# A change to a kernel

A Trainium2 kernel in raw Bass. Each change is traced through the code before it is run; then its result is given, and at the end why.

## The inputs

From the reference program:

~~~python
kernel_name = 'mk_adaln_d1_jaxref_r8_2c10f5'
~~~

The reference program's inputs, by name, type and shape:

~~~text
L0_attn_hidden_states: float32 [16, 256, 128]
L0_attn_Wq: float32 [256, 128]
L0_attn_Wk: float32 [256, 128]
L0_attn_Wv: float32 [128, 128]
L0_attn_Wo: float32 [128, 128]
L0_ffn_Ws: float32 [128, 8]
L0_ffn_bs: float32 [8]
L0_ffn_W1: float32 [8, 128, 512]
L0_ffn_b1: float32 [8, 512]
L0_ffn_W2: float32 [8, 512, 128]
L0_ffn_b2: float32 [8, 128]
L0_c: float32 [16, 128]
L0_wmod: float32 [128, 768]
~~~

## The kernel

This version passes the check below. Parts that the changes do not touch are left out, as marked.

~~~python
import concourse.bass as bass
from concourse import mybir
from contextlib import ExitStack
def adaln_block_kernel(
    nc: bass.Bass,
    x: bass.AP,
    wqk: bass.AP,
    wv: bass.AP,
    wo: bass.AP,
    ws: bass.AP,
    bs: bass.AP,
    w1: bass.AP,
    b1: bass.AP,
    w2: bass.AP,
    b2: bass.AP,
    c: bass.AP,
    wmod: bass.AP,
    out: bass.AP,
):
# ... lines 20 to 24 left out
    ALU = mybir.AluOpType
    ACT = mybir.ActivationFunctionType
    AX = mybir.AxisListType
    P = 128
    NTOK, D = x.shape
    NB = c.shape[0]
    SEQ = NTOK // NB
    NT = NTOK // P
    HD = 8
    PAIRS = D // HD // 2
    FD = 16
    UT = 4
    UTOK = UT * P
    UNITS = NT // UT
    BK = 64
    NE = ws.shape[1]
    F = w1.shape[2]
    FC = F // P
    CAP = NTOK // NE
    CT = CAP // P
    EPS_LN = 1e-5
    EPS_DEN = 2e-12
    ROW = 2 * D + NE
    NC = 8
    NXG = 5
    NOB = 3
    PIECES = [(e, 0, CT) for e in range(NE - 1)] + [(NE - 1, 0, 2), (NE - 1, 2, CT)]
    LATE = NXG + 1
    NACT = 1024
    SHIFTS = [27, 24, 21, 18, 15, 12, 9, 6, 3, 0]
    COL0, COL3, COL1 = 0, 256, 320
# ... lines 56 to 62 stand in the diff
            return ctx.enter_context(nc.sbuf_tensor(name, shape, dt))
        def sem(name):
            return ctx.enter_context(nc.semaphore(name))
        xall = sb("xall", [P, NT, D], fp32)
        b1_sb = sb("b1_sb", [P, NE, FC], fp32)
        b2_sb = sb("b2_sb", [P, NE, D], fp32)
        bs_sb = sb("bs_sb", [P, NE], fp32)
        ws_sb = sb("ws_sb", [P, NE], fp32)
        wqk_sb = sb("wqk_sb", [P, 4, P], fp32)
        wv_sb = sb("wv_sb", [P, 2, PAIRS * HD], fp32)
        wo_sb = sb("wo_sb", [P, D], fp32)
# ... lines 74 to 80 stand in the diff
        ca_t = sb("ca_t", [P, NB], fp32)
        sa_t = sb("sa_t", [P, NB], fp32)
        c_t = sb("c_t", [P, NB], fp32)
        stats1 = sb("stats1", [P, UT, 6], fp32)
        mom1 = [sb(f"mom1_{p}", [P, UT, 2], fp32) for p in range(2)]
        vare1 = sb("vare1", [P, UT], fp32)
        rstd1 = [sb(f"rstd1_{p}", [P, UT], fp32) for p in range(2)]
        xn1 = sb("xn1", [P, UT, D], fp32)
        h_t = sb("h_t", [P, UTOK], fp32)
        area = sb("area", [P, 4, 16, UTOK], bf16)
        area_f = area[:, :, :, :].rearrange("p a h t -> p (a h t)").bitcast(fp32)
        HALF = 2 * 16 * UTOK // 2
        q_sb = [[area_f[:, (2 * p + g) * UTOK:(2 * p + g + 1) * UTOK] for g in range(2)] for p in range(2)]
        k_bd = [[area_f[:, 4 * UTOK + (2 * p + g) * 2 * UTOK:4 * UTOK + (2 * p + g + 1) * 2 * UTOK]
                 .rearrange("p (b a k) -> p b a k", b=UTOK // BK, a=2) for g in range(2)] for p in range(2)]
        wmod_sb = area_f[:, HALF:HALF + 6 * D]
        taken = [HALF + 6 * D]
        def small(n):
            at = taken[0]
            taken[0] += n * D
            v = area_f[0:NB, at:at + n * D]
            return v if n == 1 else v.rearrange("b (n d) -> b n d", n=n)
        c_sb, c_exp, c_den, c_sig, c_silu = (small(1) for _ in range(5))
        mod_sb, g_sign, g_mag, modout = small(6), small(2), small(2), small(4)
        iota_i = area_f[:, taken[0]:taken[0] + CT + CAP].bitcast(i32)
        own2 = area_f[:, taken[0] + CT + CAP:taken[0] + CT + CAP + P].rearrange("p (h e c) -> p h e c", h=2, e=NE)
        area_b = area[:, :, :, :].rearrange("p a h t -> p (a h t)")
        p_all = area_f[:, 0:NTOK // 2]
        p_odd = area_f[:, NTOK // 2:NTOK // 2 + NACT]
        pr_rep = area_f[:, NTOK:NTOK + NTOK // 2].rearrange("p (t e c) -> p t e c", t=NT, e=NE)
        hits = area_b[:, 4 * NTOK - NTOK // 2:4 * NTOK]
        signs = area_b[:, 3 * NTOK:3 * NTOK + NACT]
        xg = [area_f[:, HALF + n * CT * ROW:HALF + (n + 1) * CT * ROW].rearrange("p (j r) -> p j r", j=CT)
              for n in range(NXG - 1)]
        xg.append(area_f[:, 0:CT * ROW].rearrange("p (j r) -> p j r", j=CT))
        at = HALF + (NXG - 1) * CT * ROW
        g_sb = area_f[:, at:at + FC * CAP].rearrange("p (k s) -> p k s", k=FC)
        at += FC * CAP
        x_t = [area_f[:, at + n * CAP:at + (n + 1) * CAP] for n in range(2)]
        at += 2 * CAP
        o_b = area_f[:, at:at + CT * D].rearrange("p (j d) -> p j d", j=CT)
# ... lines 122 to 130 left out
        xc1 = sb("xc1", [P, UT, D], fp32)
        row_i = sb("row_i", [P, 1], i32)
        eps_at = sb("eps_at", [P, 2], fp32)
        y_t = [sb(f"y_t{b}", [P, SEQ // 32, 2, 32], fp32) for b in range(2)]
        y_s = sb("y_s", [P, 2 * SEQ // 32, 32], fp32)
        rec = sb("rec", [P, 2 * SEQ // 32, 2], fp32)
        y_n = sb("y_n", [P, 2 * SEQ // 32, 2, HD], fp32)
        y_d = [sb(f"y_d{b}", [P, SEQ], fp32) for b in range(2)]
        gated = sb("gated", [P, 2, D], fp32)
        x1 = [sb(f"x1_{b}", [P, 2, D], fp32) for b in range(2)]
# ... lines 141 to 144 left out
        xn2 = sb("xn2", [P, 2, D], fp32)
        h2c = sb("h2c", [P, 2, D], fp32)
        h2 = [sb(f"h2_{b}", [P, 2, D], fp32) for b in range(2)]
        y_n2 = y_n[:, :, :, :].rearrange("p g a d -> p (g a d)").rearrange("p (t d) -> p t d", t=2)
        h2_t = sb("h2_t", [P, SEQ], fp32)
# ... lines 150 to 156 left out
        pr_te = sb("pr_te", [P, NT, NE], fp32)
# ... lines 158 to 171 left out
        blk32 = sb("blk32", [P, P], bf16)
        before32 = sb("before32", [P, P], bf16)
        upto = sb("upto", [P, P], bf16)
        after = sb("after", [P, P], bf16)
        slot = sb("slot", [P, CT], fp32)
        slot_i = sb("slot_i", [P, CAP], mybir.dt.int16)
        pick = sb("pick", [P, 2, 4, 2 * NT + 1], bf16)
        pick_t = sb("pick_t", [P, 4, P], bf16)
        n_tile = sb("n_tile", [P, 4], bf16)
        first = sb("first", [P, 4], fp32)
        begun = sb("begun", [P, 4, CAP], bf16)
        low = sb("low", [P, 2, CT, P], bf16)
        inside = sb("inside", [P, NE, CT], fp32)
        tok_i = sb("tok_i", [P, NE, CT], i32)
        idx = sb("idx", [P, NE, CT], i32)
        o_sb = [sb(f"o_sb{n}", [P, CT, D], fp32) for n in range(NOB)]
        ps = ctx.enter_context(nc.psum_tensor("ps", [P, 8, 512], fp32))
        B_F2, B_PV, B_FR, B_PO = 4, 5, 6, 7
        T_BANK = 0
        SLOT_BANK = [6, 0, 1, 2, 3, 7, 4, 5]
        s_x = sem("x_loaded")
        s_x1t = sem("second_unit_loaded")
        s_wa = sem("projection_weights_loaded")
        s_wb = sem("output_weights_loaded")
        s_wf = sem("ffn_weights_loaded")
        s_c = sem("cond_loaded")
        s_k0 = sem("consts_zeroed")
        s_const = sem("consts_ready")
        s_vz = sem("v_zeroed")
        s_vinit = sem("v_ones_ready")
# ... lines 202 to 208 stand in the diff
        s_ve1 = sem("ln1_var_eps")
        s_rs1 = sem("ln1_rstd")
        s_xn1 = sem("xn1_ready")
        s_htp = sem("h_t_psum")
        s_ht = sem("h_t_ready")
        s_qp = sem("q_psum")
        s_kp = sem("k_psum")
        s_q = sem("q_ready")
        s_k = [sem(f"k_ready{g}") for g in range(2)]
        s_fill = sem("filler_zeroed")
        s_hi = sem("head_index")
        s_hm = sem("head_masks")
        s_vp = sem("v_psum")
        s_v = sem("v_ready")
        s_scp = sem("scores_psum")
        s_sq = sem("squared")
        s_mk = sem("masked")
        s_pv = sem("pv_done")
        s_cs = sem("csum_ready")
        s_yt = sem("y_t_ready")
        s_ys = sem("y_token_blocks")
        s_rec = sem("rec_ready")
        s_yn = sem("y_normalised")
        s_yd = sem("y_d_ready")
        s_at = sem("attn_psum")
        s_ga = sem("gated_ready")
        s_x1 = sem("x1_ready")
        s_x1o = [sem(f"x1_stored{b}") for b in range(2)]
        s_st2 = sem("ln2_stats")
        s_mo2 = sem("ln2_moments")
# ... lines 239 to 260 left out
        s_pte = sem("probs_by_token")
        s_pro = sem("probs_stored")
# ... lines 263 to 284 left out
        s_in = sem("inside_ready")
        s_tok = sem("token_ready")
        s_idx = sem("index_ready")
        s_in0 = sem("first_column_inside")
        s_tok0 = sem("first_column_token")
        s_idx0 = sem("first_column_index")
        s_xg = [sem(f"gathered{n}") for n in range(NXG)]
        s_xh = [sem(f"last_rows{n}") for n in range(2)]
        s_xtp = sem("x_t_psum")
        s_xt = sem("x_t_ready")
# ... lines 295 to 302 left out
            if isinstance(v, int) and v <= 0:
                return
            eng.wait_ge(s, v)
        def units(eng, unit):
            unit(0, 0, True, False)
            unit(1, 1, False, False)
            with eng.Fori(0, (UNITS - 4) // 2) as it:
                for par in (0, 1):
                    unit(it * 2 + (2 + par), par, False, False)
            unit(UNITS - 2, 0, False, False)
            unit(UNITS - 1, 1, False, True)
        s_turn = sem("turn")
        def alone(eng):
            eng.sem_inc(s_turn, 1)
        block = ctx.enter_context(nc.Block(no_gpsimd_drain=True))
        @block.sync
        def _(eng):
            eng.dma_start(c_sb[:, :], c).then_inc(s_c, 16)
            for bb in range(2):
                eng.sem_inc(s_x1o[bb], 16)
                eng.sem_inc(s_h2o[bb], 16)
            xv = x.rearrange("(t p) d -> p t d", p=P)
            eng.dma_start(wmod_sb, wmod).then_inc(s_mod[10], 16)
            eng.dma_start(wqk_sb[:, :, :], wqk.rearrange("p (g m) -> p g m", g=4)).then_inc(s_wa, 16)
            eng.dma_start(wv_sb[:, :, :], wv.rearrange("p (a m) -> p a m", a=2)).then_inc(s_wa, 16)
            eng.dma_start(xall[:, UT:2 * UT, :], xv[:, UT:2 * UT, :]).then_inc(s_x1t, 16)
            eng.dma_start(wo_sb[:, :], wo).then_inc(s_wb, 16)
            eng.dma_start(ws_sb[:, :], ws).then_inc(s_wb, 16)
            eng.dma_start(bs_sb[:, :], bs.unsqueeze(0).broadcast_to([P, NE])).then_inc(s_wb, 16)
            eng.wait_ge(s_x, 16)
            for n in range(NX - 1):
# ... lines 334 to 343 stand in the diff
            def store_x1(v, bb, last=False):
                if last:
                    eng.wait_ge(s_x1l, 1)
                else:
                    eng.wait_ge(s_x1, 2 * v + bb + 2)
                eng.dma_start(out[bass.ds((v * 2 + bb) * SEQ, SEQ), :].rearrange("(t p) d -> p t d", p=P),
                              x1[bb][:, :, :]).then_inc(s_x1o[bb], 16)
            def store_h2(v, bb, last=False):
                if last:
                    eng.wait_ge(s_h2l, 1)
                else:
# ... lines 355 to 375 stand in the diff
            eng.sem_inc(s_h2c, 1)
            nc.gpsimd.iota(head_i[:, :], pattern=[[0, 1]], base=0, channel_multiplier=1).then_inc(s_hi, 1)
            nc.gpsimd.memset(ident[:, :], 0.0).then_inc(s_k0, 1)
            nc.gpsimd.memset(ones_f[:, :], 1.0)
            nc.gpsimd.memset(mask[:, :, :], 1.0).then_inc(s_k0, 1)
            for p in range(2):
                nc.gpsimd.memset(wgt[p][:, :, 0, SEQ:SEQ + 3], 1.0)
                nc.gpsimd.memset(wgt[p][:, :, 1, SEQ:SEQ + 1], 0.0)
                nc.gpsimd.memset(wgt[p][:, :, 1, SEQ + 1:SEQ + 3], 1.0)
                nc.gpsimd.memset(wgt2[p][:, :, :, 2 * BK:2 * BK + 2], 0.0)
                nc.gpsimd.memset(wgt2[p][:, :, :, 2 * BK + 2:2 * BK + 3], 1.0)
            eng.wait_ge(s_k0, 2)
            nc.gpsimd.affine_select(out=ident[:, :], in_=ident[:, :], compare_op=ALU.not_equal, fill=1.0,
                                    base=0, pattern=[[-1, P]], channel_multiplier=1)
            nc.gpsimd.affine_select(out=mask[:, :, :], in_=mask[:, :, :], compare_op=ALU.is_ge, fill=0.0, base=0,
                                    pattern=[[0, 2], [1, BK]], channel_multiplier=-1)
            nc.gpsimd.memset(half_neg[:, :], -0.5).then_inc(s_const, 1)
            eng.dma_start(b1_sb[:, :, :], b1.rearrange("p (e k) -> p e k", e=NE)).then_inc(s_bias, 16)
            eng.dma_start(b2_sb[:, :, :].rearrange("p e d -> p (e d)"),
                          b2.rearrange("e d -> (e d)").unsqueeze(0).broadcast_to([P, NE * D])).then_inc(s_bias, 16)
            def routing_constants():
                nc.gpsimd.memset(own2[:, :, :, :], 1.0)
                nc.gpsimd.memset(blk32[:, :], 1.0)
                nc.gpsimd.memset(upto[:, :], 1.0)
                nc.gpsimd.memset(after[:, :], 1.0)
                nc.gpsimd.memset(sel[:, :], 0.0)
                nc.gpsimd.memset(pick[:, :, :, 0:1], 0.0)
                nc.gpsimd.memset(pick_t[:, :, P - 1:P], 1.0).then_inc(s_cb, 1)
                eng.wait_ge(s_cb, 1)
                nc.gpsimd.affine_select(out=own2[:, :, :, :], in_=own2[:, :, :, :], compare_op=ALU.is_ge, fill=0.0,
# ... lines 406 to 442 left out
                rstd(2 * v + bb, s_mo2, s_ve2, s_rs2, mom2, vare2[:, :], rstd2[:, :])
            def residual_add(v, bb):
                eng.wait_ge(s_x1o[bb], 16 * v + 16)
                eng.wait_ge(s_ga, 2 * v + bb + 1)
                t0 = v * UT + 2 * bb
                nc.gpsimd.tensor_tensor(x1[bb][:, :, :], gated[:, :, :], xall[:, bass.ds(t0, 2), :], ALU.add)\
                    .then_inc(s_x1, 1)
            def modulate2(v, bb):
                eng.wait_ge(s_h2o[bb], 16 * v + 16)
                n = 2 * v + bb
                eng.wait_ge(s_xn2, n + 1)
                b = v * 2 + bb
                nc.gpsimd.tensor_tensor(h2c[:, :, :], xn2[:, :, :],
                                        cb_sb[:, bass.ds(b, 1), :].broadcast_to([P, 2, D]), ALU.mult).then_inc(s_h2c, 1)
                eng.wait_ge(s_h2c, n + 2)
                nc.gpsimd.tensor_tensor(h2[bb][:, :, :], h2c[:, :, :],
                                        sb_sb[:, bass.ds(b, 1), :].broadcast_to([P, 2, D]), ALU.add).then_inc(s_h2, 1)
            def normalise1(u, par):
                eng.wait_ge(s_rs1, u + 1)
                wait(eng, s_htp, u)
                per_token = lambda t: t.unsqueeze(2).broadcast_to([P, UT, D])
                nc.gpsimd.tensor_tensor(xc1[:, :, :], xall[:, bass.ds(u * UT, UT), :], per_token(mom1[par][:, :, 0]),
                                        ALU.subtract).then_inc(s_xc1, 1)
                eng.wait_ge(s_xc1, u)
                k = nc.gpsimd.tensor_tensor(xn1[:, :, :], xc1[:, :, :], per_token(rstd1[par][:, :]), ALU.mult)
                k.then_inc(s_xn1, 1)
            rstd1_of(0, 0)
            rstd1_of(1, 1)
            def unit(u, par, first, last):
                v = u - 1
# ... lines 473 to 480 stand in the diff
                if not first:
                    residual_add(v, 0)
                    rstd2_of(v, 0)
                    residual_add(v, 1)
                    modulate2(v, 0)
                    rstd2_of(v, 1)
                    modulate2(v, 1)
                if not (isinstance(u, int) and u >= UNITS - 2):
                    rstd1_of(u + 2, par)
            units(eng, unit)
            v = UNITS - 1
            residual_add(v, 0)
# ... lines 493 to 508 stand in the diff
                       .then_inc(s_xh[j // 2] if e == NE - 1 else s_xg[e % NXG], 16)
            def scatter(e):
                if e:
                    eng.wait_ge(s_sc, 16 * CT * e)
                for j in range(CT):
                    eng.wait_ge(s_o, CT * e + j + 1)
                    eng.indirect_dma_start(out=out[:, :],
# ... lines 516 to 525 stand in the diff
            for e in range(1, NXG):
                gather(e)
            scatter(0)
            gather(5, 0, 2)
            scatter(1)
            gather(5, 2, 4)
            scatter(2)
            gather(6, 0, 2)
            scatter(3)
            gather(6, 2, 4)
            scatter(4)
            gather(7, 0, 2)
            scatter(5)
            gather(7, 2, 4)
            scatter(6)
            scatter(7)
            eng.wait_ge(s_sc, 16 * CT * NE)
        @block.scalar
        def _(eng):
            eng.dma_start(xall[:, 0:UT, :], x.rearrange("(t p) d -> p t d", p=P)[:, 0:UT, :]).then_inc(s_x, 16)
            eng.wait_ge(s_c, 16)
            nc.scalar.activation(c_exp[:, :], c_sb[:, :], ACT.Exp, scale=-1.0).then_inc(s_mod[0], 1)
            eng.wait_ge(s_const, 1)
            for p in range(2):
                k = nc.scalar.activation(v_bd[p][:, :, :, :].rearrange("p j r d -> p (j r d)")
                                         .rearrange("p (a b) -> p a b", b=P),
                                         ones_f[:, :].unsqueeze(1).broadcast_to([P, 16, P]), ACT.Copy, scale=0.0)
            k.then_inc(s_vz, 1)
            def q_copy(u, g, par):
                eng.wait_ge(s_qp, 2 * u + g + 1)
                nc.scalar.activation(q_sb[par][g], ps[:, B_FR if g else B_F2, :], ACT.Copy).then_inc(s_q, 1)
# ... lines 557 to 563 left out
            def modulate1(u):
                eng.wait_ge(s_htp, u + 1)
                for bb in range(2):
                    b = u * 2 + bb
                    k = nc.scalar.activation(h_t[:, bb * SEQ:(bb + 1) * SEQ], ps[:, B_FR, bb * SEQ:(bb + 1) * SEQ],
                                             ACT.Identity, scale=ca_t[:, bass.ds(b, 1)], bias=sa_t[:, bass.ds(b, 1)])
# ... lines 570 to 590 left out
            def h2_copy(v, bb, bank=B_PO):
                eng.wait_ge(s_h2p, 2 * v + bb + 1)
                nc.scalar.activation(h2_t[:, :], ps[:, bank, 0:SEQ], ACT.Copy).then_inc(s_h2t, 1)
            eng.wait_ge(s_mod[11], 1)
# ... lines 595 to 601 left out
                if not first and not (isinstance(u, int) and u == 1):
                    h2_copy(v - 1, 1)
                square(u, 0, 0, 0)
                square(u, 0, 0, 1)
                q_copy(u, 1, par)
                square(u, 0, 1, 0)
                square(u, 0, 1, 1)
                if not last:
                    modulate1(u + 1)
                square2(u, 1)
                square(u, 1, 0, 0)
                square(u, 1, 0, 1)
                if not first:
                    h2_copy(v, 0)
                if not last:
                    q_copy(u + 1, 0, 1 - par)
                    k_copy(u + 1, 1 - par)
                square(u, 1, 1, 0)
                square(u, 1, 1, 1)
                if not last:
                    v_copies(u + 1, 1 - par)
            units(eng, unit)
            h2_copy(UNITS - 2, 1)
            h2_copy(UNITS - 1, 0)
            h2_copy(UNITS - 1, 1, T_BANK)
            eng.wait_ge(s_cb, 2)
            eng.wait_ge(s_sh, 1)
            nc.scalar.activation(ex[:, :, :], sh[:, :, :], ACT.Exp).then_inc(s_ex, 1)
            eng.wait_ge(s_pr, 1)
            nc.scalar.activation(pr_rep[:, NT // 2:NT, :, :],
# ... lines 632 to 637 stand in the diff
            for n in range(len(SHIFTS) - 1):
                eng.wait_ge(s_podd, 2)
                eng.wait_ge(s_bs, n + 2)
                with nc.allow_low_precision(reason="whole numbers up to 2048 are exact in float16"):
                    nc.scalar.activation(signs, p_odd, ACT.Sign, scale=-1.0, bias=base[:, 1:2].bitcast(fp32),
                                         accum_out=cnt_s[:, :]).then_inc(s_cns, 1)
                if n < 2:
                    nc.scalar.activation(p_all[:, 512 * n:512 * n + 512], ps[:, n, :], ACT.Copy).then_inc(s_pex, 1)
            eng.wait_ge(s_nt, 1)
            nc.scalar.activation(pick_t[:, :, 0:P - 1], ps[:, 2, :].rearrange("p (g q) -> p g q", g=4)[:, :, 0:P - 1],
                                 ACT.Copy).then_inc(s_pkt, 1)
            eng.wait_ge(s_bias, 32)
            for n, (e, j0, j1) in enumerate(PIECES):
                for k in range(FC):
                    eng.wait_ge(s_h1, FC * n + k + 1)
                    nc.scalar.activation(g_sb[:, k, j0 * P:j1 * P], ps[:, k, j0 * P:j1 * P], ACT.Gelu_apprx_tanh,
                                         bias=b1_sb[:, e, k:k + 1]).then_inc(s_g, 1)
        @block.vector
        def _(eng):
            eng.sem_inc(s_lg, 1)
            nc.vector.memset(begun[:, 0, :], 0.0).then_inc(s_fill, 1)
            eng.wait_ge(s_mod[0], 1)
            nc.vector.tensor_scalar(c_den[:, :], c_exp[:, :], 1.0, None, ALU.add).then_inc(s_mod[1], 1)
            eng.wait_ge(s_mod[1], 1)
            nc.vector.reciprocal(c_sig[:, :], c_den[:, :]).then_inc(s_mod[2], 1)
            eng.wait_ge(s_mod[2], 1)
            nc.vector.tensor_tensor(c_silu[:, :], c_sb[:, :], c_sig[:, :], ALU.mult).then_inc(s_mod[3], 1)
            def moments1(n, par):
                wait(eng, s_mo1, n)
                for t in range(UT):
                    k = nc.vector.bn_stats(stats1[:, t, :],
                                           xall[:, bass.ds(n * UT + t, 1), :].rearrange("p o d -> p (o d)"))
# ... lines 670 to 683 left out
            def mask_first(u, qd, bb):
                eng.wait_ge(s_sq, 6 * u + 3 * qd + bb + 2)
                w = wgt[bb]
                m2 = mask[:, :, :].rearrange("p a q -> p (a q)").unsqueeze(1).broadcast_to([P, 4, 2 * BK])
                m1 = mask[:, 0:1, :].broadcast_to([P, 4, BK])
# ... lines 689 to 692 left out
            def mask_2(u, qd):
                eng.wait_ge(s_sq, 6 * u + 3 * qd + 1)
                d = wgt2[qd][:, :, :, 0:BK].rearrange("p c b q -> p (c b) q")
                nc.vector.scalar_tensor_tensor(d, d, 1.0, mask[:, 0:1, :].broadcast_to([P, 8, BK]), ALU.add, ALU.mult)\
                    .then_inc(s_mk, 1)
            def y_out(Q, bb, qd):
                eng.wait_ge(s_pv, Q + 1)
                nc.vector.tensor_scalar(csum[:, 1:4], ps[:, B_PV, SEQ:SEQ + 3], csum[:, 0:1], None, ALU.add).then_inc(s_cs, 1)
                eng.wait_ge(s_cs, Q + 1)
                nc.vector.tensor_tensor(y_t[bb][:, :, qd, :].rearrange("p (i s) k -> p i s k", s=2),
                                        ps[:, B_PV, 0:SEQ].rearrange("p (i s k) -> p i s k", s=2, k=32),
                                        csum[:, :].unsqueeze(2).unsqueeze(3).broadcast_to([P, 4, 2, 32]), ALU.add)\
                    .then_inc(s_yt, 1)
            def y_norm(v, bb):
# ... lines 707 to 713 left out
                nc.vector.tensor_tensor(y_n[:, :, :, :],
                                        y_s[:, :, 0:2 * HD + 2].rearrange("p g (a d) -> p g a d", a=2)[:, :, :, 0:HD],
                                        rec[:, :, :].unsqueeze(3).broadcast_to([P, 2 * SEQ // 32, 2, HD]), ALU.mult)\
# ... lines 717 to 720 left out
            def gate(v, bb, bank=B_PO):
                eng.wait_ge(s_at, 2 * v + bb + 1)
                eng.wait_ge(s_x1, 2 * v + bb + 1)
                nc.vector.tensor_tensor(gated[:, :, :], ps[:, bank, SEQ:2 * SEQ].rearrange("p (t d) -> p t d", t=2),
                                        ga_sb[:, bass.ds(v * 2 + bb, 1), :].broadcast_to([P, 2, D]), ALU.mult)\
# ... lines 726 to 753 left out
            def last_modulate(v):
# ... lines 755 to 757 left out
                nc.vector.tensor_tensor(y_n2, xn2[:, :, :], cb_sb[:, b:b + 1, :].broadcast_to([P, 2, D]), ALU.mult)\
                    .then_inc(s_h2cl, 1)
                eng.wait_ge(s_h2cl, 1)
                nc.vector.tensor_tensor(h2[1][:, :, :], y_n2, sb_sb[:, b:b + 1, :].broadcast_to([P, 2, D]), ALU.add)\
                    .then_inc(s_h2l, 1)
            def logits(v, bb, bank=B_PO):
                eng.wait_ge(s_lgp, 2 * v + bb + 1)
                nc.vector.tensor_tensor(lg[:, :, bass.ds(v * UT + 2 * bb, 2)],
                                        ps[:, bank, SEQ:SEQ + 2 * NE].rearrange("p (t e) -> p e t", t=2),
                                        bs_sb[:, :].unsqueeze(2).broadcast_to([P, NE, 2]), ALU.add).then_inc(s_lg, 1)
            eng.wait_ge(s_mod[4], 1)
            nc.vector.tensor_copy(c_t[:, :], ps[:, 0, 0:NB]).then_inc(s_mod[5], 1)
            eng.wait_ge(s_x, 16)
            moments1(0, 0)
            eng.wait_ge(s_mod[6], 1)
            nc.vector.tensor_scalar(ca_t[:, :], ps[:, 0, NB:2 * NB], 1.0, None, ALU.add)
            nc.vector.tensor_copy(sa_t[:, :], ps[:, 0, 2 * NB:3 * NB]).then_inc(s_mod[11], 1)
# ... lines 775 to 806 left out
            def mod_rows():
                eng.wait_ge(s_mod[12], 1)
                nc.vector.tensor_copy(mod_sb[:, :, :].rearrange("b n d -> b (n d)")[:, 0:512], ps[0:NB, B_PO, :])
                nc.vector.tensor_copy(mod_sb[:, :, :].rearrange("b n d -> b (n d)")[:, 512:768], ps[0:NB, B_PV, 0:256])\
                    .then_inc(s_mod[7], 1)
            def gates():
                eng.wait_ge(s_mod[7], 1)
                g = mod_sb[:, 2:6:3, :]
                nc.vector.tensor_scalar(g_sign[:, :, :], g, 0.0, 2.0, ALU.is_ge, ALU.mult)
                nc.vector.scalar_tensor_tensor(g_mag[:, :, :], g, -1.0, g, ALU.mult, ALU.max).then_inc(s_mod[8], 1)
                eng.wait_ge(s_mod[8], 1)
                nc.vector.tensor_scalar(g_mag[:, :, :], g_mag[:, :, :], 0.25, None, ALU.max).then_inc(s_mod[8], 1)
                eng.wait_ge(s_mod[8], 2)
                nc.vector.scalar_tensor_tensor(modout[:, 0:4:3, :], g_sign[:, :, :], 1.0, g_mag[:, :, :],
                                               ALU.subtract, ALU.mult)
                nc.vector.tensor_scalar(modout[:, 1, :], mod_sb[:, 4, :], 1.0, None, ALU.add)
                nc.vector.tensor_copy(modout[:, 2, :], mod_sb[:, 3, :]).then_inc(s_mod[9], 1)
            def unit(u, par, first, last):
# ... lines 825 to 834 left out
                if first:
                    mod_rows()
# ... lines 837 to 860 left out
                if not (isinstance(u, int) and u >= UNITS - 2):
# ... lines 862 to 871 left out
            v = UNITS - 1
# ... lines 873 to 892 left out
            eng.wait_ge(s_lg, 2 * UNITS + 1)
            link(nc.vector.tensor_reduce(mx[:, :], lg[:, :, :].rearrange("p e t -> p t e"), AX.X, ALU.max))
            nc.vector.tensor_tensor(sh[:, :, :], lg[:, :, :], mx[:, :].unsqueeze(1).broadcast_to([P, NE, NT]),
# ... lines 896 to 899 left out
            nc.vector.tensor_tensor(pr[:, :, :], ex[:, :, :], rsm[:, :].unsqueeze(1).broadcast_to([P, NE, NT]),
# ... lines 901 to 905 left out
            nc.vector.tensor_copy(pr_rep[:, 0:NT // 2, :, :],
                                  pr[:, :, 0:NT // 2].rearrange("p e t -> p t e").unsqueeze(3)
                                  .broadcast_to([P, NT // 2, NE, NC])).then_inc(s_rep[0], 1)
# ... lines 909 to 913 left out
            for n, shift in enumerate(SHIFTS):
# ... lines 915 to 919 left out
                with nc.allow_low_precision(reason="whole numbers up to 2048 are exact in float16"):
# ... lines 921 to 927 left out
                elif not last:
# ... lines 929 to 934 left out
                if summed:
                    eng.wait_ge(s_nb, n + 1)
                    nc.vector.scalar_tensor_tensor(base[:, :], steps_up[:, :].broadcast_to([P, 2]), 2.0 ** shift,
# ... lines 938 to 940 left out
                    .then_inc(s_dl, 1)
                eng.wait_ge(s_dl, n - sum(t >= 9 for t in SHIFTS) + 1)
                if last:
                    nc.vector.tensor_tensor(base[:, 0:1], base[:, 0:1], delta[:, :], ALU.bitwise_or).then_inc(s_bs, 1)
                else:
                    nc.vector.tensor_tensor(base[:, :], next_base[:, :], delta[:, :].broadcast_to([P, 2]),
                                            ALU.bitwise_or).then_inc(s_bs, 1)
            eng.wait_ge(s_bs, len(SHIFTS) + 2)
            nc.vector.tensor_scalar(thr_sel[:, :], sel[:, :], base[:, 0:1].bitcast(fp32), None, ALU.mult)\
                .then_inc(s_ts, 1)
            eng.wait_ge(s_thp, 1)
            for h in range(2):
                thr_b = ps[:, 4, 64 + 4 * h:68 + 4 * h].unsqueeze(2).broadcast_to([P, 4, NT])
                nc.vector.tensor_tensor(pick[:, h, :, 1:NT + 1], pr[:, 4 * h:4 * h + 4, :], thr_b, ALU.is_gt)
                k = nc.vector.tensor_tensor(pick[:, h, :, NT + 1:2 * NT + 1], pr[:, 4 * h:4 * h + 4, :], thr_b, ALU.is_equal)
            k.then_inc(s_pick, 1)
            eng.wait_ge(s_ptk, 1)
            nc.vector.tensor_copy(n_tile[:, :], ps[:, 2, P - 1:512:P]).then_inc(s_nt, 1)
            eng.wait_ge(s_fp, 1)
            nc.vector.tensor_copy(first[:, :], ps[:, 3, 0:4]).then_inc(s_first, 1)
            eng.wait_ge(s_first, 1)
            for h in range(2):
                for a in range(2):
                    g = 2 * a + h
                    k = nc.vector.tensor_scalar(begun[:, g, :], slot_i[:, :], first[:, g:g + 1], None, ALU.is_ge)
                k.then_inc(s_beg, 1)
            def count_inside(e, j0=0, j1=CT):
                eng.wait_ge(s_sl, e // 4 + 1)
                for j in range(j0, j1):
                    k = nc.vector.tensor_scalar(low[:, e % 2, j, 0:P - 1], ps[:, SLOT_BANK[e], j * P:(j + 1) * P - 1],
# ... lines 971 to 976 stand in the diff
                                           ALU.mult, ALU.add).then_inc(s_tok0, 1)
            count_inside(0, 1, CT)
            eng.wait_ge(s_tok0, 1)
            nc.vector.tensor_scalar(idx[:, 0, 0:1], tok_i[:, 0, 0:1], NTOK - 1, None, ALU.bitwise_and).then_inc(s_idx0, 1)
            for e in range(NE):
                eng.wait_ge(s_in, e + 1)
                j0 = 0 if e else 1
                nc.vector.scalar_tensor_tensor(tok_i[:, e, j0:], ps[:, SLOT_BANK[e], (j0 + 1) * P - 1:512:P], float(P),
                                               inside[:, e, j0:], ALU.mult, ALU.add).then_inc(s_tok, 1)
                if 0 < e < NE - 1:
                    count_inside(e + 1)
                eng.wait_ge(s_tok, e + 1)
# ... lines 989 to 1000 stand in the diff
                if e >= NOB:
                    eng.wait_ge(s_sc, 16 * CT * (e - NOB + 1))
                g = xg[e % NXG]
                for j in range(j0, j1):
                    c = CT * e + j
                    eng.wait_ge(s_op, c + 1)
                    if e:
                        eng.wait_ge(s_o, c - CT + 1)
                    nc.vector.tensor_tensor(o_b[:, j, :], ps[:, 4 + j % 2, j * P:(j + 1) * P], b2_sb[:, e, :], ALU.add)\
                        .then_inc(s_ob, 1)
                    eng.wait_ge(s_ob, c + 1)
                    nc.vector.scalar_tensor_tensor(o_sb[e % NOB][:, j, :], o_b[:, j, :],
                                                   g[:, j, 2 * D + e:2 * D + e + 1], g[:, j, D:2 * D],
                                                   ALU.mult, ALU.mult).then_inc(s_o, 1)
                if LATE <= n + 1 < len(PIECES):
                    x_copy(n + 1)
        @block.tensor
        def _(eng):
            mm = nc.tensor.matmul
            tr = nc.tensor.transpose
            def to_h_t(u):
                eng.wait_ge(s_xn1, u + 1)
                wait(eng, s_q, 2 * u)
                for t in range(UT):
                    k = tr(ps[:, B_FR, t * P:(t + 1) * P], xn1[:, t, :], ident[:, :])
                k.then_inc(s_htp, 1)
            def project_q(u, g):
                eng.wait_ge(s_ht, u + 1)
                if g:
                    eng.wait_ge(s_k[0], u + 1)
# ... lines 1031 to 1047 left out
            def score(par, qd, bb, key, cc, col):
                t0 = bb * SEQ
                r = slice(2 * FD * cc, 2 * FD * cc + 2 * FD)
                return mm(ps[:, cc, col:col + SEQ - key * BK],
                          k_bd[par][qd][r, 4 * bb + key, :, :].rearrange("p a k -> p (a k)"),
                          q_sb[par][qd][r, t0 + key * BK:t0 + SEQ], start=True, stop=True)
# ... lines 1054 to 1067 left out
            def weighted(u, par, qd, bb):
# ... lines 1069 to 1071 left out
                blocks = [wgt[bb][:, :, 0, 0:SEQ + 3], wgt[bb][:, :, 1, BK:SEQ + 3],
                          wgt2[qd][:, :, bb, 0:2 * BK + 3], wgt[bb][:, :, 1, 0:BK]]
                for j in range(4):
                    for cc in range(4):
                        k = mm(ps[32 * cc:32 * cc + 32, B_PV, j * BK:SEQ + (3 if j < 3 else 0)],
# ... lines 1077 to 1079 left out
            def project_out(v, bb, bank=B_PO):
# ... lines 1081 to 1083 left out
                elif bank == B_PO:
                    eng.wait_ge(s_ga, 2 * v + 1)
                for t in range(2):
                    k = mm(ps[:, bank, SEQ + t * P:SEQ + (t + 1) * P], y_d[bb][:, t * P:(t + 1) * P], wo_sb[:, :],
# ... lines 1088 to 1101 left out
            def route(v, bb, bank=B_PO):
                eng.wait_ge(s_h2t, 2 * v + bb + 1)
                for t in range(2):
                    k = mm(ps[:, bank, SEQ + t * NE:SEQ + (t + 1) * NE], h2_t[:, t * P:(t + 1) * P], ws_sb[:, :],
# ... lines 1106 to 1113 left out
            eng.wait_ge(s_mod[3], 1)
            tr(ps[:, 0, 0:NB], c_silu[:, :], ident[0:NB, 0:NB]).then_inc(s_mod[4], 1)
            eng.wait_ge(s_mod[5], 1)
            eng.wait_ge(s_mod[10], 16)
            mm(ps[:, 0, NB:2 * NB], wmod_sb[:, D:2 * D], c_t[:, :], start=True, stop=True)
            mm(ps[:, 0, 2 * NB:3 * NB], wmod_sb[:, 0:D], c_t[:, :], start=True, stop=True).then_inc(s_mod[6], 1)
# ... lines 1120 to 1126 left out
            eng.wait_ge(s_mod[11], 1)
            def unit(u, par, first, last):
# ... lines 1129 to 1133 left out
                if first:
                    mm(ps[0:NB, B_PO, :], c_t[:, :], wmod_sb[:, 0:512], start=True, stop=True)
                    mm(ps[0:NB, B_PV, 0:256], c_t[:, :], wmod_sb[:, 512:768], start=True, stop=True).then_inc(s_mod[12], 1)
# ... lines 1137 to 1147 left out
                if first:
                    eng.wait_ge(s_mod[7], 1)
# ... lines 1150 to 1170 left out
            v = UNITS - 1
# ... lines 1172 to 1175 left out
            eng.wait_ge(s_sq, 6 * UNITS)
# ... lines 1177 to 1190 left out
            for n in range(len(SHIFTS)):
                last = n == len(SHIFTS) - 1
                if not last:
                    eng.wait_ge(s_cns, n + 1)
                    mm(ps[:, 4, 0:NE * NC], cnt_s[:, 0:1].broadcast_to([P, P]), fold_s[:, :], start=True, stop=False)
                eng.wait_ge(s_cnt, n + 1)
                mm(ps[:, 4, 0:NE * NC], cnt[:, 0:1].broadcast_to([P, P]), fold[:, :], start=last, stop=True)                    .then_inc(s_tot, 1)
# ... lines 1198 to 1215 left out
                        for q in range(4):
                            g = 2 * a + h
                            k = mm(ps[:, SLOT_BANK[4 * h + q], j * P:(j + 1) * P],
                                   begun[32 * q:32 * q + 32, g, j * P:(j + 1) * P],
                                   pick_t[32 * q:32 * q + 32, g, :], start=(a == 0), stop=(a == 1))
                k.then_inc(s_sl, 1)
            eng.wait_ge(s_wf, 16 * (1 + NE))
            def to_x_t(n):
                e, j0, j1 = PIECES[n]
                if e == NE - 1:
                    eng.wait_ge(s_xh[j0 // 2], 32)
                else:
                    eng.wait_ge(s_xg[e % NXG], 16 * CT * (e // NXG + 1))
                if n == 1:
                    eng.wait_ge(s_idx, 6)
                if n >= 2:
                    eng.wait_ge(s_xt, n - 1)
                for j in range(j0, j1):
                    k = tr(ps[:, 6 + n % 2, j * P:(j + 1) * P], xg[e % NXG][:, j, 0:D], ident[:, :])
                k.then_inc(s_xtp, 1)
            to_x_t(0)
            for n, (e, j0, j1) in enumerate(PIECES):
                eng.wait_ge(s_xt, n + 1)
                for k in range(FC):
                    if n:
                        eng.wait_ge(s_g, FC * (n - 1) + k + 1)
                    else:
                        eng.wait_ge(s_idx, k + 2)
                    mm(ps[:, k, j0 * P:j1 * P], w1_sb[:, e, k * P:(k + 1) * P], x_t[n % 2][:, j0 * P:j1 * P],
                       start=True, stop=True).then_inc(s_h1, 1)
                if n + 1 < LATE:
                    to_x_t(n + 1)
                eng.wait_ge(s_g, FC * n + FC)
                if n < 2:
                    eng.wait_ge(s_idx, 7 + n)
                for j in range(j0, j1):
                    if CT * e + j >= 2:
                        eng.wait_ge(s_ob, CT * e + j - 1)
                    for k in range(FC):
                        last = mm(ps[:, 4 + j % 2, j * P:(j + 1) * P], g_sb[:, k, j * P:(j + 1) * P], w2_sb[:, e, k, :],
                                  start=(k == 0), stop=(k == FC - 1))
                    last.then_inc(s_op, 1)
                if LATE <= n + 1 < len(PIECES):
                    to_x_t(n + 1)
def kernel(L0_attn_hidden_states, L0_attn_Wq, L0_attn_Wk, L0_attn_Wv, L0_attn_Wo, L0_ffn_Ws, L0_ffn_bs, L0_ffn_W1,
           L0_ffn_b1, L0_ffn_W2, L0_ffn_b2, L0_c, L0_wmod):
    import numpy as np
    import concourse.bacc as bacc
    from concourse import mybir as _mybir
    from concourse.bass_utils import run_bass_kernel_spmd
    a = np.asarray
    nb, seq, d = L0_attn_hidden_states.shape
    heads, fd, hd, p = 16, 16, 8, 128
    feat = lambda w: a(w).reshape(2, 1, p, d).transpose(3, 0, 1, 2)
    wqk = np.concatenate([feat(L0_attn_Wq), feat(L0_attn_Wk)], axis=2).reshape(d, 4 * p)
    wv = a(L0_attn_Wv).reshape(heads // 2, 2, hd, d).transpose(3, 1, 0, 2).reshape(d, d)
    wo = a(L0_attn_Wo).T.reshape(2, 4, 2 * hd, d).transpose(1, 0, 2, 3).reshape(d, d)
    ne, _, f = L0_ffn_W1.shape
    b1 = a(L0_ffn_b1).reshape(ne, f // p, p).transpose(2, 0, 1).reshape(p, ne * (f // p))
    ins = {
        "x": a(L0_attn_hidden_states).reshape(nb * seq, d), "wqk": wqk, "wv": wv, "wo": wo,
        "ws": a(L0_ffn_Ws), "bs": a(L0_ffn_bs), "w1": a(L0_ffn_W1), "b1": b1, "w2": a(L0_ffn_W2), "b2": a(L0_ffn_b2),
        "c": a(L0_c), "wmod": a(L0_wmod),
    }
    nc = bacc.Bacc("TRN2", target_bir_lowering=False, num_devices=1)
    arrays, args = {}, []
    for name, v in ins.items():
        v = np.ascontiguousarray(v)
        arrays[f"in_{name}"] = v
        args.append(nc.dram_tensor(f"in_{name}", v.shape, _mybir.dt.from_np(v.dtype), kind="ExternalInput").ap())
    args.append(nc.dram_tensor("out_y", (nb * seq, d), _mybir.dt.float32, kind="ExternalOutput").ap())
# ... lines 1287 to 1289 left out
~~~

## The check

Each version is built for the chip and then run in the instruction-level simulator with its race detector on. The run must end, and the outputs must be finite and agree with the reference within bounds. A version can fail by a data race, a semaphore race, a deadlock, NaN or inf, wrong values, a read of memory that it has not written, or a refusal by the build. The simulator fills memory that was never written with NaN and refuses most reads of bytes that still belong to an earlier tile.

## Change 1, to the kernel above

~~~diff
--- before.py
+++ after.py
@@ -56,7 +56,7 @@
     WH = 260
     W2 = 132
     rows = nc.dram_tensor("token_rows", (NTOK, ROW), fp32).ap()
-    modrow = nc.dram_tensor("mod_rows", (3, NB * D), fp32).ap()
+    modrow = nc.dram_tensor("mod_rows", (4, NB * D), fp32).ap()
     ctx = ExitStack()
     with ctx:
         def sb(name, shape, dt):
@@ -74,7 +74,6 @@
         ident = sb("ident", [P, P], fp32)
         ones_f = sb("ones_f", [P, P], fp32)
         mask = sb("mask", [P, 2, BK], fp32)
-        gb_mod = sb("gb_mod", [NB, D], fp32)
         half_neg = sb("half_neg", [P, UT], fp32)
         modb = sb("modb", [P, 3, NB, D], fp32)
         ga_sb, cb_sb, sb_sb = (modb[:, n, :, :] for n in range(3))
@@ -202,7 +201,6 @@
         s_mod = [sem(f"mod_step{n}") for n in range(13)]
         s_modst = sem("mod_rows_stored")
         s_bc = sem("mod_broadcast")
-        s_gbk = sem("gb_kept")
         s_gbrow = sem("gb_rows_stored")
         s_st1 = sem("ln1_stats")
         s_mo1 = sem("ln1_moments")
@@ -334,10 +332,10 @@
                 t0, t1 = (2 * UT + k * (NT - 2 * UT) // (NX - 1) for k in (n, n + 1))
                 eng.dma_start(xall[:, t0:t1, :], xv[:, t0:t1, :]).then_inc(s_x, 16)
             eng.wait_ge(s_mod[9], 1)
-            for n in range(3):
+            for n in range(4):
                 eng.dma_start(modrow[n, :].rearrange("(b d) -> b d", b=NB), modout[:, n, :])\
                    .then_inc(s_modst, 16)
-            eng.wait_ge(s_modst, 48)
+            eng.wait_ge(s_modst, 64)
             for n, t in enumerate((ga_sb, cb_sb, sb_sb)):
                 eng.dma_start(t[:, :, :].rearrange("p b d -> p (b d)"),
                               modrow[n, :].unsqueeze(0).broadcast_to([P, NB * D])).then_inc(s_bc, 16)
@@ -355,21 +353,26 @@
                     eng.wait_ge(s_h2, 2 * v + bb + 1)
                 eng.dma_start(rows[bass.ds((v * 2 + bb) * SEQ, SEQ), 0:D].rearrange("(t p) d -> p t d", p=P),
                               h2[bb][:, :, :]).then_inc(s_h2o[bb], 16)
+            def store_gate(v, bb):
+                b = v * 2 + bb
+                eng.dma_start(rows[bass.ds(b * SEQ, SEQ), D:2 * D],
+                              modrow[3, bass.ds(b * D, D)].unsqueeze(0).broadcast_to([SEQ, D])).then_inc(s_gbrow, 16)
             def unit(u, par, first, last):
                 if not first:
                     for bb in range(2):
                         store_x1(u - 1, bb)
                         store_h2(u - 1, bb)
+                    for bb in range(2):
+                        store_gate(u - 1, bb)
             units(eng, unit)
+            for bb in range(2):
+                store_gate(UNITS - 1, bb)
             for bb in range(2):
                 store_x1(UNITS - 1, bb, bb == 1)
                 store_h2(UNITS - 1, bb, bb == 1)
             eng.dma_start(w1_sb, w1.rearrange("e p f -> p e f")).then_inc(s_wf, 16)
             for e in range(NE):
                 eng.dma_start(w2_sb[:, e, :, :], w2[e, :, :].rearrange("(k p) d -> p k d", p=P)).then_inc(s_wf, 16)
-            eng.wait_ge(s_pte, 1)
-            with nc.allow_non_contiguous_dma(reason="eight probabilities a token"):
-                eng.dma_start(rows[:, 2 * D:ROW].rearrange("(t p) e -> p t e", p=P), pr_te[:, :, :]).then_inc(s_pro, 16)
         @block.gpsimd
         def _(eng):
             eng.sem_inc(s_x1, 1)
@@ -473,8 +476,6 @@
                 if not last:
                     normalise1(u + 1, 1 - par)
                 if first:
-                    eng.wait_ge(s_mod[9], 1)
-                    nc.gpsimd.tensor_copy(gb_mod[:, :], modout[:, 3, :]).then_inc(s_gbk, 1)
                     routing_constants()
                     eng.wait_ge(s_bc, 48)
                     eng.wait_ge(s_x, 16 * NX)
@@ -493,16 +494,11 @@
             rstd2_of(v, 0)
             modulate2(v, 0)
             rstd2_of(v, 1)
-            eng.wait_ge(s_gbk, 1)
-            eng.dma_start(rows[:, D:2 * D].rearrange("(b n) d -> b n d", b=NB),
-                          gb_mod[:, :].unsqueeze(1).broadcast_to([NB, SEQ, D])).then_inc(s_gbrow, 16)
             def gather(e, j0=0, j1=CT):
                 if j0 == 0 and e >= NXG:
                     eng.wait_ge(s_o, CT * (e - NXG + 1))
                 for j in range(j0, j1):
-                    if e == 0 and j == 0:
-                        eng.wait_ge(s_idx0, 1)
-                    elif j == j0:
+                    if j == j0 and (e or j):
                         eng.wait_ge(s_idx, e + 1)
                     eng.indirect_dma_start(out=xg[e % NXG][:, j, :], out_offset=None, in_=rows[:, :],
                                            in_offset=bass.IndirectOffsetOnAxis(ap=idx[:, e, j:j + 1].bitcast(u32), axis=0))\
@@ -516,10 +512,11 @@
                                            out_offset=bass.IndirectOffsetOnAxis(ap=idx[:, e, j:j + 1].bitcast(u32), axis=0),
                                            in_=o_sb[e % NOB][:, j, :], in_offset=None, compute_op=ALU.add)\
                        .then_inc(s_sc, 16)
+            eng.wait_ge(s_idx0, 1)
             for bb in range(2):
                 eng.wait_ge(s_x1o[bb], 16 * UNITS + 16)
                 eng.wait_ge(s_h2o[bb], 16 * UNITS + 16)
-            eng.wait_ge(s_gbrow, 16)
+            eng.wait_ge(s_gbrow, 16 * 2 * UNITS)
             eng.wait_ge(s_pro, 16)
             gather(0, 0, 1)
             gather(0, 1, CT)
@@ -632,6 +629,9 @@
                                  pr[:, :, NT // 2:NT].rearrange("p e t -> p t e").unsqueeze(3)
                                  .broadcast_to([P, NT // 2, NE, NC]), ACT.Copy).then_inc(s_rep[1], 1)
             nc.scalar.activation(pr_te[:, :, :].rearrange("p t e -> p e t"), pr[:, :, :], ACT.Copy).then_inc(s_pte, 1)
+            eng.wait_ge(s_pte, 1)
+            with nc.allow_non_contiguous_dma(reason="eight probabilities a token"):
+                eng.dma_start(rows[:, 2 * D:ROW].rearrange("(t p) e -> p t e", p=P), pr_te[:, :, :]).then_inc(s_pro, 16)
             for n in range(2, 4):
                 eng.wait_ge(s_ptp, n + 1)
                 nc.scalar.activation(p_all[:, 512 * n:512 * n + 512], ps[:, n, :], ACT.Copy).then_inc(s_pall, 1)
@@ -971,6 +971,10 @@
                                                 slot[:, j:j + 1], -float(P), ALU.is_le, ALU.add,
                                                 accum_out=inside[:, e, j:j + 1])
                 k.then_inc(s_in0 if j1 == 1 else s_in, 1)
+            def x_copy(n):
+                e, j0, j1 = PIECES[n]
+                eng.wait_ge(s_xtp, n + 1)
+                nc.vector.tensor_copy(x_t[n % 2][:, j0 * P:j1 * P], ps[:, 6 + n % 2, j0 * P:j1 * P]).then_inc(s_xt, 1)
             count_inside(0, 0, 1)
             eng.wait_ge(s_in0, 1)
             nc.vector.scalar_tensor_tensor(tok_i[:, 0, 0:1], ps[:, SLOT_BANK[0], P - 1:P], float(P), inside[:, 0, 0:1],
@@ -989,12 +993,9 @@
                 nc.vector.tensor_scalar(idx[:, e, j0:], tok_i[:, e, j0:], NTOK - 1, None, ALU.bitwise_and).then_inc(s_idx, 1)
                 if e == 0:
                     count_inside(1)
-            def x_copy(n):
-                e, j0, j1 = PIECES[n]
-                eng.wait_ge(s_xtp, n + 1)
-                nc.vector.tensor_copy(x_t[n % 2][:, j0 * P:j1 * P], ps[:, 6 + n % 2, j0 * P:j1 * P]).then_inc(s_xt, 1)
+                if e == 6:
+                    x_copy(0)
             eng.wait_ge(s_bias, 32)
-            x_copy(0)
             for n, (e, j0, j1) in enumerate(PIECES):
                 if n + 1 < LATE:
                     x_copy(n + 1)
~~~

### Trace

1. Hunks in order.
 - `modrow` grows from 3 to 4 DRAM rows.
 - SBUF `gb_mod` and semaphore `s_gbk` go.
 - sync stores four `modout` rows and waits `s_modst` 64.
 - `store_gate` is new on sync: DRAM to DRAM, into `rows[.., D:2*D]`, incrementing `s_gbrow`.
 - The `pr_te` store leaves sync.
 - gpsimd loses the `s_mod[9]` wait, the `gb_mod` copy, the `s_gbk` wait and the gate DMA.
 - `gather` takes its `s_idx0` wait outside, and `s_gbrow` is awaited at `16 * 2 * UNITS`.
 - scalar gains the `pr_te` store.
 - vector: `x_copy` is defined earlier, and `x_copy(0)` runs inside the index loop at `e == 6`, touching banks 6/7, `s_xtp`, `s_xt` and `x_t`.

2. Sizes. `PIECES` and the `s_xh` count of 32 for two columns fit CT = 4, so CAP = 512, NTOK = 4096, NT = 32, UNITS = 8. `wqk_sb` and the D-wide matmuls give D = 128; SEQ = 256, NB = 16, ROW = 264.

3. Is row 3 of `modout` ready when sync reads it? `modout[:, 0:4:3, :]` writes rows 0 and 3, and `.then_inc(s_mod[9], 1)` sits on the last of three vector instructions. The Trainium skill calls VectorE strict FIFO and says a next op does not start until the pipe empties; row 0 already used this order. `modrow[3, :]` exists with four rows. Four DMAs give 64, and 64 is awaited before any reader. Each DMA adds 16, so only all four complete reach 64.

4. Are the bytes of `modout` overwritten too early, now that gpsimd does not wait for `s_mod[9]`? `small` starts at HALF + 768 = 8960; `modout` spans 10880 to 11392. `iota_i` is 11392 to 11908 and `own2` 11908 to 12036, so the constants written there do not touch it. The gathers into `xg[2]` and `xg[3]` (10304 to 12416) come after `s_gbrow`, whose DMAs sync issues after `s_modst` 64. Ordered.

5. `store_gate` count. Units u = 1..7 issue two each for v = 0..6, which is 14; the tail adds two for v = 7, total 16 = 2 * UNITS. The awaited value, 256, is the full sum. First trip: b = 0, rows 0 to 255, `modrow[3, 0:128]`. Middle, u = 4: b = 6, 7. Last: b = 14, 15, rows 3584 to 4095. Source and destination shapes are both [256, 128]. Columns 128:256 are disjoint from `store_h2` (0:128) and the probabilities (256:264). sync waits on nothing extra here, so the tail stores cannot block.

6. `pr_te` on scalar: the activation increments `s_pte`, the same queue waits for 1, then issues the DMA. ScalarE queues are HWDGE in the Trainium skill. `s_pro` still reaches 16 and gpsimd waits for it. On sync the old wait stood last, so nothing followed it that loses an order.

7. `gather`: for (0,0,1), `e or j` is 0, so no wait inside; `eng.wait_ge(s_idx0, 1)` precedes it on the same engine. For (0,1,4), j = 1 waits `s_idx` 1. For (5,2,4), j = 2 waits 6. Could the early wait hang gpsimd? Between it and the gather stand only waits, so nothing that vector needs is held back.

8. `x_copy(0)` at e = 6: could it deadlock? It waits `s_xtp` 1. `to_x_t(0)` needs `s_wf` and all gathers of expert 0, which need `s_idx` 1, the stores and `s_pro`. None needs index 8 or anything later on vector. It closes. `x_t[0]` begins at HALF + 4224 + 2048 = 14464, outside the buffers vector reads for index 7. The definition now precedes the use.

9. What did the old position of `x_copy(0)` order? It stood after the whole loop, so `s_xt` = 1 came after the read of expert 7's slot bank. Tensor starts with `eng.wait_ge(s_xt, n + 1)`, so all its later PSUM writes inherited that. Now a write to a slot bank that vector still reads after `x_copy(0)` must rest on another wait, such as one on `s_idx`.
 - `SLOT_BANK = [6, 0, 1, 2, 3, 7, 4, 5]`: e = 1..4 use banks 0..3, e = 5 uses 7, e = 6 uses 4, e = 7 uses 5.
 - First-layer matmuls, k = 0..3, write banks 0..3 after `s_idx` k + 2: correct.
 - `to_x_t(0)` writes bank 6 after gathers that need `s_idx` 1: correct.
 - `to_x_t(1)` writes bank 7 after `s_idx` 6: correct.

10. Second layer, n = 0: `eng.wait_ge(s_idx, 7 + n)` waits for 7. Then j = 0 writes `ps[:, 4, 0:128]`, expert 6's bank, finished at 7. j = 1 writes `ps[:, 5, 128:256]`, expert 7's bank, which needs `s_idx` 8. Is there another wait? `CT * e + j >= 2` is false for j = 1, so no `s_ob` wait. The first `s_ob` wait comes at j = 2.

11. What does vector still do with bank 5? At e = 6 the order is `count_inside(7)`, the index op (`s_idx` 7), `x_copy(0)` (`s_xt` 1). Then e = 7 runs `tok_i[:, 7, 0:]` from `ps[:, 5, 127:512:128]`, columns 127, 255, 383, 511. Column 255 lies in the j = 1 output. This read follows both increments that tensor awaits.

12. Can another chain order them? Tensor also awaits `s_g` 4; scalar's Gelu needs `s_bias` and `s_h1`, neither from a later vector instruction. `s_xg[1]` needs `s_idx` 2. `s_xt` 2 is awaited only at n = 1. Nothing connects the e = 7 read to the j = 1 write. In time, vector's read will normally run well before, since tensor has four matmuls, a transpose group and Gelu in between, so the values would probably stay right. The Trainium skill requires PSUM to be guarded by bank × quadrant, and here both column 255 and the bank are shared unguarded.

13. Remaining: bank 4 at j = 2 waits `s_ob` 1, after the loop; n = 1 waits `s_idx` 8. Both are sound.

14. Weighing: the DRAM gate path, the semaphore totals and the moved waits hold. The moved `x_copy(0)` removes the only order between vector's read of bank 5 for expert 7 and tensor's second output column. The forecast is a data race in PSUM bank 5, found by the detector although timing is likely benign; a pass would need the detector to take the already higher `s_idx` value as order.

Verdict before the run: it fails with a data race (chance of passing: 17 in 100).

### Result

The version failed with a data race.

~~~text
PsumBankConflict: PSUM bank conflict (core 0): PE WRITE(ps) and the earlier DVE READ(ps) both use PSUM bank 5, partitions 0-31, and nothing orders them: the earlier instruction is DVE instruction #584 and engine PE is only synchronized with DVE instructions through #583.
Prior Instruction I-2512 : DVE TensorScalarPtr wait:S[inside_ready]>=8 out=[dt.int32@tok_i_set+28:[[32, 128], [1, 4]]] in=[dt.float32@ps_set+2687:[[4096, 128], [128, 4]], 128, dt.float32@inside_set+28:[[32, 128], [1, 4]]] op0=AluOpType.mult reverse0=False op1=AluOpType.add reverse1=False apply_transpose=False is_tensor_scalar_addr=False is_scalar_tensor_tensor=True is_tensor_tensor_scan=False negate_second_output=False  update:S[token_ready]++1
Current Instruction I-4253 :  PE Matmult out=[dt.float32@ps_set+2688:[[4096, 128], [1, 128]]] in=[dt.float32@modb_set:[[6144, 128], [1, 128]], dt.float32@area_set+12544:[[16384, 128], [1, 128]]] start_tensor_calc=True stop_tensor_calc=False tile_size=(128, 128) tile_position=(0, 0) 
  Fil
~~~

## Trying a fix

Steps 10 and 11 found it: DVE #584 is the `tok_i` read for e = 7 (offset 2687, bank 5 column 127), #583 is `x_copy(0)`, and PE's write at 2688 is n = 0, j = 1, k = 0. That column must wait for `s_idx` 8.

~~~diff
--- before.py
+++ after.py
@@ -1248,7 +1248,7 @@
                     to_x_t(n + 1)
                 eng.wait_ge(s_g, FC * n + FC)
-                if n < 2:
-                    eng.wait_ge(s_idx, 7 + n)
                 for j in range(j0, j1):
+                    if n == 0 and j < 2:
+                        eng.wait_ge(s_idx, 7 + j)
                     if CT * e + j >= 2:
                         eng.wait_ge(s_ob, CT * e + j - 1)
~~~

Index 8 is computed after the `s_tok` 8 wait, which the bank 5 read satisfies, so `s_idx` 8 orders that read before j = 1. Column j = 0 keeps its wait for 7, and n = 1 inherits 8 in queue order. Vector reaches index 8 without needing any second-layer output, so no deadlock arises. The remaining risk is a fault elsewhere in the change, in the DRAM gate stores or left-out lines. Chance of passing: 88 in 100.

The patched version passed the check.

The patched version passes, so the run bears out the cause; it was not run on a chip. The patch cures the fault: at n = 0, column j = 1 waits for `s_idx` 8, while j = 0 keeps its wait for 7 and can still overlap expert 7's index step. What it gives up is a start of j = 1 before index 8. Dropping the separate wait at n = 1 loses no order, since tensor has passed 8 by then.

## Why change 1 failed

In the first kernel `x_copy(0)` stood after the whole index loop, so `s_xt` 1 followed expert 7's read of its slot bank, and tensor's `eng.wait_ge(s_xt, n + 1)` covered every later PSUM write.

The deciding rule, from the Trainium skill's page on PSUM, is that two engines on one bank × quadrant must be ordered, whether or not they touch the same columns. The page says that overlapping in time raises `PSUM_COLLISION`. Whether these two would overlap on a chip is not run: after tensor passes `s_xt` 1, the four first-layer matmuls, four transposes, the Gelus and the four j = 0 matmuls into bank 4 stand before the write, so likely they would not.

The trace in hindsight. The forecast was right, and steps 10 and 11 decided it; step 12 rightly found no other chain. Step 12 counts too few matmuls in between: the four of j = 0, which write bank 4, also stand before the j = 1 write.

Step 3 is false in "a next op does not start until the pipe empties" as an ordering ground. The skill's page on VectorE, from which the step quotes, also says that a next op that is not held starts earlier, and that the DRAIN is not a data-visibility fence. The `modout` order over three vector instructions is thus not settled by that sentence; the patched version keeps those lines and passes.

The recounts hold: 256 for `s_gbrow`, `modout` at 10880 to 11392, `x_t[0]` at 14464. The first result settles step 14's doubt: the wait for `s_idx` 7 did not count as order for expert 7's read. The patched version's pass shows no second fault that this check finds.

To carry over. When an instruction whose semaphore gates another engine moves earlier in its queue, list every access it used to follow, reads and writes alike. For each PSUM bank × quadrant among them that the other engine then reads or writes, find a wait, direct or through a chain, that covers the last such access.
